# A change to a kernel

A Trainium2 kernel in raw Bass. Each change is traced through the code before it is run; then its result is given, and at the end why.

## The inputs

From the reference program:

~~~python
kernel_name = 'mk_cond_resid_d4_seqx_r4_e2dbf8'
~~~

The reference program's inputs, by name, type and shape:

~~~text
x: float32 [64, 64, 512]
itok_B_1_198: int32 [64]
itok_Bx257_0_4111: int32 [64, 257]
itok_B_37_3939: int32 [64]
itok_B_0_15: int32 [64]
itok_B_0_6: int32 [64]
L0_cond_weights: float32 [200, 64, 64]
L1_cond_Wq: float32 [512, 512]
L1_cond_Wk: float32 [256, 512]
L1_cond_Wv: float32 [256, 512]
L1_cond_Wo: float32 [512, 512]
L1_cond_q_norm_scale: float32 [64]
L1_cond_k_norm_scale: float32 [64]
L1_cond_k_blocks: float32 [4112, 4, 16, 64]
L1_cond_v_blocks: float32 [4112, 4, 16, 64]
L2_cond_W: float32 [16, 512, 512]
L2_cond_b: float32 [16, 512]
L3_cond_W: float32 [512, 512]
L3_cond_A: float32 [8, 16, 512]
L3_cond_Bm: float32 [8, 512, 16]
L3_cond_scalings: float32 [8]
~~~

## The kernel

This version passes the check below. Parts that the changes do not touch are left out, as marked.

~~~python
from contextlib import ExitStack
import concourse.bass as bass
from concourse import mybir
F32 = mybir.dt.float32
I32 = mybir.dt.int32
F32R = mybir.dt.float32r
BF16 = mybir.dt.bfloat16
ALU = mybir.AluOpType
ACT = mybir.ActivationFunctionType
AXX = mybir.AxisListType.X
NB, T, D = 64, 64, 512
PAIRS = NB // 2
P = 128
KC = D // P
H, G, HD = 8, 4, 64
GP = G // 2
BLOCK, NBLK, NPOOL = 16, 257, 4112
WINDOW = 256
SCALE = 256.0 ** -0.5
EPS = 1e-6
SLOTS = 21
SPAN = SLOTS * BLOCK
CH = SPAN // 3
NCH = 3
WSLOTS = 5
NW = NB * WSLOTS
SLOT_MAX = NBLK - SLOTS
RUNS, WRUNS = NBLK - SLOTS + 1, NBLK - WSLOTS + 1
MSPLIT = 512 // (2 * BLOCK)
A_MAX = (NBLK * BLOCK - T) - BLOCK * SLOT_MAX
MASKW = SPAN + A_MAX
BIG = float(1 << 17)
NEG = -1e30
KVW = 2 * G * HD
E, NA, RANK, S0 = 16, 8, 16, 200
BD_CLEARED = 3
IDENT_MADE = 5
N_CONST = 19
SPLACE = NB * SLOTS // 3
SPER = SLOTS // 3
SHIFTW = CH + (SPER - 1) * BLOCK
EARLY = 8
PI = 3.141592653589793
C1, C2 = 6.28125, 0.0019353071795864769
MAGIC = 12582912.0
class Pair:
    def __init__(self, i, par):
        self.i, self.par, self.n = i, par, i * 2 + par
    def move(self, by):
        return Pair(self.i + (self.par + by) // 2, (self.par + by) % 2)
def at(tile, per_tile, i):
    return tile * per_tile + (i + 1)
def wait(eng, sem, value):
    if isinstance(value, int) and value <= 0:
        return
    eng.wait_ge(sem, value)
def wait_all(eng, passed, *pairs):
    for sem, value in pairs:
        wait(eng, sem, value)
    eng.sem_inc(passed, 1)
def exact_products(mm, out, pairs, start, stop):
    todo = [(l, r) for lh, ll, rh, rl in pairs for l, r in ((lh, rh), (lh, rl), (ll, rh))]
    for i, (l, r) in enumerate(todo):
        last = mm(out, l, r, start=start and i == 0, stop=stop and i == len(todo) - 1)
    return last
def build(nc, t, out):
    ctx = ExitStack()
    with ctx:
        def sb(name, shape, dt=F32):
            return ctx.enter_context(nc.sbuf_tensor(name, shape, dt))
        def sem(name):
            return ctx.enter_context(nc.semaphore(name))
        bank = [ctx.enter_context(nc.psum_tensor(f"bank{i}", [P, 512], F32)) for i in range(8)]
        x1_d = nc.dram_tensor("x1_scratch", [PAIRS, P, D], F32).ap()
        qt_d = nc.dram_tensor("qt_scratch", [PAIRS, P, D], F32).ap()
        kv_d = nc.dram_tensor("kv_scratch", [NB * T, KVW], F32).ap()
        tab_d = nc.dram_tensor("tab_scratch", [NB, SLOTS], F32).ap()
        tabw_d = nc.dram_tensor("tabw_scratch", [NB, WSLOTS], F32).ap()
# ... lines 79 to 92 left out
        KVE = sb("KVE", [CH, 2 * NCH * KVW])
        idxs_e = sb("idxs_e", [CH, 2, 2 * NCH], I32)
        QT = sb("QT", [P, 2, KC, T])
        NWL = KC * D * 2 + KC * P + D
        wlh = sb("wlh", [P, NWL], F32R)
        wll = sb("wll", [P, NWL], F32R)
        def late(tile, which):
            a, n = {"wo": (0, D), "w3": (KC * D, D), "a": (2 * KC * D, P), "b": (2 * KC * D + KC * P, D)}[which]
            k = 1 if which == "b" else KC
            return tile[:, a:a + k * n].rearrange("p (k n) -> p k n", k=k)
        s_const = sem("const_ready")
        s_small = sem("small_in")
        s_tabg = sem("page_numbers_in")
        s_posin = sem("positions_in")
        s_pass_pool = sem("pool_passed")
        s_pass_dve = sem("dve_passed")
        s_prep = sem("prep_step")
        s_wqkv = [sem(f"wqkv_in{k}") for k in range(KC)]
        s_wlate = sem("late_weights_in")
        s_tabout = sem("tables_out")
        s_tabin = sem("tables_back")
        s_cnt = sem("counts_ready")
        s_lw = sem("writers_ready")
        s_placed = sem("writers_placed")
        s_idx = sem("indices_ready")
        s_arg = sem("angles_ready")
        s_sin = sem("sines_ready")
        s_cond = sem("cond_in")
        s_ve = sem("values_out_of_psum")
        s_wqh = sem("wqkv_high")
        s_wq = sem("wqkv_split")
        s_wlh = sem("late_high")
        s_wl = sem("late_split")
        s_xth = sem("x1t_high")
        s_sum = sem("rotation_summed")
        s_rsum = sem("rotation_half")
        s_ri = sem("norm_ready")
        s_xin = sem("x_in")
        s_bd = sem("w0_block_ready")
        s_l0 = sem("l0_done")
        s_x1 = sem("x1_ready")
        s_xtp = sem("x1_turned")
        s_xt = sem("x1t_ready")
        s_qps = sem("q_done")
        s_kvps = sem("kv_done")
        s_qe = sem("q_copied")
        s_kve = sem("kv_copied")
        s_var = sem("variance_ready")
        s_sd = sem("deviation_ready")
        s_rope = sem("rope_step")
        s_qr = sem("rotated_ready")
        s_kr = sem("keys_rotated")
        s_krl = sem("last_keys_rotated")
        s_qtp = sem("q_turned")
        s_qt = sem("qt_ready")
        s_x1o = sem("x1_out")
        s_qto = sem("qt_out")
        s_kvo = sem("kv_out")
        s_reg_e = [sem(f"gather_args{i}") for i in range(2)]
        s_old_e = [sem(f"kv_old{i}") for i in range(2)]
        s_new_e = [sem(f"kv_new{i}") for i in range(2)]
        pa = ExitStack()
        with pa:
            def sa(name, shape, dt=F32):
                return pa.enter_context(nc.sbuf_tensor(name, shape, dt))
            wlr = sa("wlr", [P, NWL])
            wqkv = wlr[:, 0:KC * 1024].rearrange("p (k n) -> p k n", k=KC)
            wqh = sa("wqh", [P, KC, 1024], F32R)
            wql = sa("wql", [P, KC, 1024], F32R)
            bd = sa("bd", [P, P])
            X = sa("X", [P, D])
            X1 = sa("X1", [P, D])
            XTH = sa("XTH", [P, KC, P], F32R)
            XTL = sa("XTL", [P, KC, P], F32R)
            QK = sa("QK", [P, H + G, HD])
            SQ = sa("SQ", [P, H + G, HD])
            RT = sa("RT", [P, H + G, HD])
            SW = sa("SW", [P, H + G, HD])
            KVR = sa("KVR", [P, KVW])
            QR = sa("QR", [P, H, HD])
            ss = sa("ss", [P, H + G])
            var = sa("var", [P, H + G])
            sd = sa("sd", [P, H + G])
            ri = sa("ri", [P, H + G])
            riL = sa("riL", [P, G])
            tab1 = sa("tab1", [P, 2, PAIRS, HD])
            tab2 = sa("tab2", [P, 2, PAIRS, HD])
            inv = sa("inv", [P, HD // 2])
            nsc = sa("nsc", [P, 2, HD])
            nscn = sa("nscn", [P, 2, HD])
            kvb = sa("kvb", [P, PAIRS], I32)
            cond = sa("cond", [1, NB], I32)
            pos = sa("pos", [P, PAIRS])
            trig = sa("trig", [P, 5, PAIRS, HD // 2])
            ang, tr, trk = trig[:, 0], trig[:, 1:3], trig[:, 3:5]
            kvi = sa("kvi", [NB, 1], I32)
            kvf = sa("kvf", [NB, 1])
            ti = sa("ti", [NB, 1], I32)
            si = sa("si", [NB, 1], I32)
            slot0 = sa("slot0", [NB, 1])
            slotw = sa("slotw", [NB, 1])
            rw = sa("rw", [NB, 1])
            kri = sa("kri", [1, NB], I32)
            krf = sa("krf", [1, NB])
            kr2 = sa("kr2", [1, NB], I32)
            kr3 = sa("kr3", [1, NB])
            i257 = sa("i257", [NB, NW], I32)
            f257 = sa("f257", [NB, NW])
            i80i = sa("i80i", [NB, WSLOTS * BLOCK], I32)
            u80 = sa("u80", [NB, WSLOTS * BLOCK])
            v80 = sa("v80", [NB, WSLOTS * BLOCK])
            c80 = sa("c80", [NB, WSLOTS, 2, BLOCK])
            uc = sa("uc", [NB, WSLOTS, 2, 2 * BLOCK], BF16)
            parts = sa("parts", [NB, NB * SLOTS], BF16)
            shiftf = sa("shiftf", [NB, SHIFTW])
# ... lines 208 to 215 left out
            tabi5 = sa("tabi5", [NB, WSLOTS], I32)
            v80b = sa("v80b", [NB, WSLOTS * BLOCK], BF16)
            later = sa("later", [NB, WSLOTS, NW], BF16)
            shared = KVE[0:NB, 0:(WSLOTS - 1) * NB * SLOTS // 2].bitcast(BF16)
# ... lines 220 to 223 left out
            flat = trig[0:NB, :, :, :].rearrange("p a b c -> p (a b c)")
            phys = flat[:, 0:SPAN].rearrange("p (m u) -> p m u", u=BLOCK)
            none, some = (trig[0:CH, 3 + i, :, :].rearrange("p b c -> p (b c)")[:, 0:NCH * NB] for i in range(2))
            ew, twb = wlr[0:NB, 0:NW], wlr[0:NB, NW:2 * NW]
# ... lines 228 to 234 left out
            N_SMALL = 6
            block = pa.enter_context(nc.Block())
            def bodies(eng, body, between={}):
                cuts = sorted({1, PAIRS - 3, PAIRS - 2, PAIRS - 1, PAIRS} | set(between))
                begin = 0
                for cut in cuts:
                    if cut + 1 - begin <= 2:
                        for p in range(begin, cut + 1):
                            body(p)
                    else:
                        with eng.Fori(begin, cut + 1) as p:
                            body(p)
                    begin = cut + 1
                    if cut in between:
                        between[cut]()
            def has_pair(q):
                return not isinstance(q, int) or 0 <= q < PAIRS
            def in_turn(*parts):
                def run():
                    for part in parts:
                        part()
                return run
            RTL, SWL = (X1[:, i * G * HD:(i + 1) * G * HD].rearrange("p (g d) -> p g d", g=G) for i in range(2))
            def is_last(p):
                return isinstance(p, int) and p == PAIRS - 1
            PREP = {}
            @block.vector
            def _(dve):
                n = [0]
                def step(ins, name=None):
                    n[0] += 1
                    ins.then_inc(s_prep, 1)
                    if name:
                        PREP[name] = n[0]
                    dve.wait_ge(s_prep, n[0])
# ... lines 270 to 272 left out
                def both(ins_of):
                    for k, turn in (0, 0.0), (1, 0.25):
                        n[0] += 1
                        ins_of(k, turn).then_inc(s_prep, 1)
                    dve.wait_ge(s_prep, n[0])
# ... lines 278 to 298 left out
                def tables(a, b):
                    hh = HD // 2
                    for q in range(2):
                        def w(tile, c):
                            return tile[:, q, c:c + hh].unsqueeze(1).to_broadcast([P, b - a, hh])
                        v.tensor_tensor(tab1[:, q, a:b, 0:hh], trk[:, 1, a:b], w(nsc, 0), ALU.mult)
                        v.tensor_tensor(tab1[:, q, a:b, hh:HD], trk[:, 1, a:b], w(nsc, hh), ALU.mult)
                        v.tensor_tensor(tab2[:, q, a:b, 0:hh], trk[:, 0, a:b], w(nsc, 0), ALU.mult)
                        step(v.tensor_tensor(tab2[:, q, a:b, hh:HD], trk[:, 0, a:b], w(nscn, hh), ALU.mult))
                def indices():
# ... lines 309 to 322 left out
                    yield
                    step(v.scalar_tensor_tensor(rw[:, :], slotw[:, :], -float(BLOCK), kvf[:, :], ALU.mult, ALU.add))
                    yield
                    step(v.scalar_tensor_tensor(krf[:, :], kr3[:, :], float(BLOCK), krf[:, :], ALU.mult, ALU.subtract))
                    yield
                    step(v.tensor_scalar(moff[:, :], krf[:, :], float(A_MAX), None, ALU.add))
# ... lines 329 to 372 left out
                    dve.wait_ge(s_cnt, 1)
                    beaten = bank[5][0:NB, 0:WSLOTS * BLOCK].rearrange("p (a b) -> p a b", a=WSLOTS)
                    for part in range(2):
                        step(v.scalar_tensor_tensor(uc[:, :, part, 0:BLOCK], beaten, 0.0, c80[:, :, part, :],
                                                    ALU.is_equal, ALU.mult), "uc")
                    yield
                    io = f257[:, 0:BLOCK].unsqueeze(1).to_broadcast([NB, SLOTS, BLOCK])
                    step(v.scalar_tensor_tensor(phys[:, :, :], tab21[:, :].unsqueeze(2).to_broadcast([NB, SLOTS, BLOCK]),
                                                float(BLOCK), io, ALU.mult, ALU.add))
                    yield
                    for n_ in range(3):
# ... lines 384 to 404 left out
                def first(q):
                    dve.wait_ge(s_xin, at(q, 16, 15))
                    dve.wait_ge(s_l0, at(q, 1, 0))
                    wait(dve, s_x1o, 16 * q)
                    wait(dve, s_xtp, q)
                    v.tensor_tensor(X1[:, :], bank[0][:, :], X[:, :], ALU.add).then_inc(s_x1, 1)
                def turned(q):
                    dve.wait_ge(s_xth, at(q, 1, 0))
                    v.tensor_tensor(XTL[:, :, :].rearrange("p a b -> p (a b)"), bank[1][:, :],
                                    XTH[:, :, :].rearrange("p a b -> p (a b)").bitcast(F32),
                                    ALU.subtract).then_inc(s_xt, 1)
                R = 5
                def rotated(p, a, b, q, which):
                    dst, tab = ((RT, tab1), (SW, tab2))[which - 1]
                    v.tensor_tensor(dst[:, a:b, :], QK[:, a:b, :],
                                    tab[:, q, bass.ds(p, 1), :].to_broadcast([P, b - a, HD]),
                                    ALU.mult).then_inc(s_rope, 1)
                def variance(a, b):
                    v.tensor_scalar(var[:, a:b], ss[:, a:b], 1.0 / HD, EPS, ALU.mult, ALU.add).then_inc(s_var, 1)
# ... lines 424 to 485 left out
                def split(high, low, raw):
                    return v.tensor_tensor(low, raw, high.bitcast(F32), ALU.subtract)
                def weight_low(k):
                    dve.wait_ge(s_wqh, k + 1)
                    split(wqh[:, k, :], wql[:, k, :], wqkv[:, k, :]).then_inc(s_wq, 1)
# ... lines 491 to 508 left out
                def go_on(n_steps, of=None):
                    def run():
                        for _ in range(n_steps):
                            next(of or work)
                    return run
                def more_tables(a, b):
                    def run():
                        dve.wait_ge(s_sin, 2)
                        tables(a, b)
                    return run
                def late_low(i):
                    def run():
                        dve.wait_ge(s_wlh, i + 1)
                        part = slice(i * 1024, (i + 1) * 1024)
                        split(wlh[:, part], wll[:, part], wlr[:, part]).then_inc(s_wl, 1)
                    return run
# ... lines 525 to 537 left out
            def _(sp):
                sp.dma_start(cond[:, :], t["cond"].rearrange("(o b) -> o b", o=1)).then_inc(s_cond, 16)
                sp.dma_start(X[:, :], x_v[0]).then_inc(s_xin, 16)
                def blocks(q):
                    numbers = [sp.value_load(cond[0:1, bass.ds(q * 2 + half, 1)], min_val=0, max_val=S0 - 1)
                               for half in range(2)]
                    wait(sp, s_l0, q)
                    for half, number in enumerate(numbers):
                        part = slice(half * T, (half + 1) * T)
                        sp.dma_start(bd[part, part], w0_v[bass.ds(number, 1)]).then_inc(s_bd, 16)
# ... lines 548 to 567 left out
                def store_qt(q):
                    sp.wait_ge(s_qt, at(q, 1, 0))
                    sp.dma_start(qt_d[bass.ds(q, 1)], QT[:, :, :, :].rearrange("p b c t -> p (b c t)")
                                 ).then_inc(s_qto, 16)
                def body(p):
# ... lines 573 to 581 left out
                    if has_pair(p - 1):
                        if is_last(p - 1):
                            sp.wait_ge(s_krl, 1)
                        else:
                            sp.wait_ge(s_kr, at(p - 1, 1, 0))
                        sp.wait_ge(s_ve, at(p - 1, 1, 0))
                        rows = X if is_last(p - 1) else KVR
                        sp.dma_start(kvd_v[bass.ds(p - 1, 1)], rows[:, :]).then_inc(s_kvo, 16)
                    if is_last(p - 1):
                        store_qt(p - 2)
                def tables_out():
                    sp.wait_ge(s_prep, PREP["tables"])
                    sp.dma_start(tab_d, tab21[:, :]).then_inc(s_tabout, 16)
                    sp.dma_start(tabw_d, tab5[:, :]).then_inc(s_tabout, 16)
                def tables_in():
                    sp.wait_ge(s_tabout, 32)
                    sp.dma_start(twb[:, :], tabw_d.rearrange("b s -> (b s)").partition_broadcast(NB)
                                 ).then_inc(s_tabin, 16)
                    sp.dma_start(trb[:, :, :].rearrange("p b s -> p (b s)"),
                                 tab_d.rearrange("b s -> (b s)").partition_broadcast(NB)).then_inc(s_tabin, 16)
                def late_weights(*loads):
                    def run():
                        sp.wait_ge(s_lw, 3)
                        for dst, src in loads:
                            sp.dma_start(dst, src).then_inc(s_wlate, 16)
                    return run
# ... lines 608 to 619 left out
            def _(pool):
                made = [0]
                def make(ins):
                    made[0] += 1
                    ins.then_inc(s_const, 1)
                    pool.wait_ge(s_const, made[0])
                def counting(tile, step, base, up):
                    make(nc.gpsimd.iota(tile, pattern=[[step, tile.shape[1]]], base=base, channel_multiplier=up))
# ... lines 628 to 638 left out
                make(nc.gpsimd.memset(mask[:, :], 0.0))
                make(nc.gpsimd.memset(uc[:, :, :, :], 0.0))
                make(nc.gpsimd.memset(shiftf[:, :], 0.0))
                for h, value in enumerate((float(T), 1.0)):
                    m = shiftf[2 * BLOCK * h:2 * BLOCK * (h + 1), :]
                    make(nc.gpsimd.affine_select(out=m, in_=m, compare_op=ALU.not_equal, fill=value,
                                                 base=(SPER - 1) * BLOCK, pattern=[[-1, SHIFTW]], channel_multiplier=1))
                for j in range(2):
                    m = mask[T * j:T * (j + 1), :]
                    make(nc.gpsimd.affine_select(out=m, in_=m, compare_op=ALU.is_ge, fill=NEG, base=A_MAX,
                                                 pattern=[[-1, MASKW]], channel_multiplier=1))
                    make(nc.gpsimd.affine_select(out=m, in_=m, compare_op=ALU.is_ge, fill=NEG,
                                                 base=WINDOW - 1 - A_MAX, pattern=[[1, MASKW]],
                                                 channel_multiplier=-1))
                assert made[0] == N_CONST
                def body(p):
                    if not has_pair(p) or is_last(p):
                        return
                    hh = HD // 2
                    g = nc.gpsimd
                    pool.wait_ge(s_rope, at(p, 5, 3))
                    g.tensor_tensor(RT[:, :, 0:hh], RT[:, :, 0:hh], SW[:, :, hh:HD], ALU.add).then_inc(s_rsum, 1)
                    pool.wait_ge(s_rsum, at(p, 1, 0))
                    g.tensor_tensor(RT[:, :, hh:HD], RT[:, :, hh:HD], SW[:, :, 0:hh], ALU.add).then_inc(s_sum, 1)
                    pool.wait_ge(s_sum, at(p, 1, 0))
                    pool.wait_ge(s_ri, at(p, 1, 0))
                    wait(pool, s_kvo, 16 * p)
                    g.tensor_tensor(KVR[:, 0:G * HD].rearrange("p (g d) -> p g d", g=G), RT[:, H:H + G, :],
                                    ri[:, H:H + G].unsqueeze(2).to_broadcast([P, G, HD]),
                                    ALU.mult).then_inc(s_kr, 1)
                    wait(pool, s_qtp, p)
                    g.tensor_tensor(QR[:, :, :], RT[:, 0:H, :], ri[:, 0:H].unsqueeze(2).to_broadcast([P, H, HD]),
                                    ALU.mult).then_inc(s_qr, 1)
                def pages():
                    pool.wait_ge(s_prep, PREP["rows"])
                    for out_, table, rows, runs in ((tabi21, "tab21", row21, RUNS), (tabi5, "tab5", row5, WRUNS)):
                        pool.indirect_dma_start(
                            out=out_[:, :], out_offset=None, in_=t[table],
                            in_offset=bass.IndirectOffsetOnAxis(ap=rows[:, 0:1], axis=0),
                            bounds_check=NB * runs - 1, oob_is_err=False).then_inc(s_tabg, 16)
                def first_rows(b, c):
                    def run():
                        if c == 0:
                            pool.wait_ge(s_idx, 1)
                            nc.gpsimd.tensor_copy(idxs_e[:, b, :], idxT[:, :, b:b + 1].rearrange("p a o -> p (a o)")
                                                  ).then_inc(s_reg_e[b], 1)
                            pool.wait_ge(s_reg_e[b], 1)
                        a = (b * NCH + c) * KVW
                        pool.indirect_dma_start(
                            out=KVE[:, a:a + KVW], out_offset=None, in_=t["pool"],
                            in_offset=bass.IndirectOffsetOnAxis(ap=idxs_e[:, b, c:c + 1], axis=0),
                            bounds_check=NPOOL * BLOCK - 1, oob_is_err=False).then_inc(s_old_e[b], 16)
                    return run
                early = {25: first_rows(0, 0), 26: in_turn(first_rows(0, 1), first_rows(0, 2))}
                early.update({27 + c: first_rows(1, c) for c in range(NCH)})
                bodies(pool, body, {9: pages} | early)
                pool.wait_ge(s_kvo, 16 * PAIRS)
                pool.wait_ge(s_old_e[0], 16 * NCH)
                for c in range(NCH):
                    pool.indirect_dma_start(
                        out=KVE[:, c * KVW:(c + 1) * KVW], out_offset=None, in_=kv_d,
                        in_offset=bass.IndirectOffsetOnAxis(ap=idxs_e[:, 0, NCH + c:NCH + c + 1], axis=0),
                        bounds_check=NB * T - 1, oob_is_err=False).then_inc(s_new_e[0], 16)
            @block.scalar
            def _(act):
                def copy(dst, src):
                    return nc.scalar.activation(dst, src, ACT.Copy)
                def turned(q):
                    act.wait_ge(s_xtp, at(q, 1, 0))
                    wait(act, s_kvps, q)
                    copy(XTH[:, :, :].rearrange("p a b -> p (a b)"), bank[1][:, :]).then_inc(s_xth, 1)
                for k in range(KC):
                    act.dma_start(wqkv[:, k, :], t["wqkv"][k * P:(k + 1) * P, :]).then_inc(s_wqkv[k], 16)
                for k in range(KC):
                    act.wait_ge(s_wqkv[k], 16)
                    copy(wqh[:, k, :], wqkv[:, k, :]).then_inc(s_wqh, 1)
                turned(0)
                def sines(turn, a, b):
                    act.wait_ge(s_arg, turn)
                    nc.scalar.activation(trk[:, :, a:b], tr[:, :, a:b], ACT.Sin).then_inc(s_sin, 1)
                sines(1, 0, EARLY)
                def late_high(i):
                    def run():
                        act.wait_ge(s_wlate, 16 * 5)
                        part = slice(i * 1024, (i + 1) * 1024)
                        copy(wlh[:, part], wlr[:, part]).then_inc(s_wlh, 1)
                    return run
                bq = bank[2][:, :].rearrange("p (h d) -> p h d", h=H)
                bk = bank[3][:, 0:G * HD].rearrange("p (g d) -> p g d", g=G)
                def keys_then_queries(p):
                    bk = bank[6][:, 0:G * HD].rearrange("p (g d) -> p g d", g=G)
                    act.wait_ge(s_kvps, p + 1)
                    act.wait_ge(s_rope, 5 * p)
                    copy(QK[:, H:H + G, :], bk)
                    nc.scalar.activation(SQ[:, H:H + G, :], bk, ACT.Square).then_inc(s_kve, 1)
                    act.wait_ge(s_x1, PAIRS)
                    copy(X[:, G * HD:KVW], bank[6][:, G * HD:KVW]).then_inc(s_ve, 1)
                    act.wait_ge(s_var, p + 1)
                    nc.scalar.activation(sd[:, H:H + G], var[:, H:H + G], ACT.Sqrt).then_inc(s_sd, 1)
                    act.wait_ge(s_qps, p + 1)
                    copy(QK[:, 0:H, :], bq)
                    nc.scalar.activation(SQ[:, 0:H, :], bq, ACT.Square).then_inc(s_qe, 1)
                    act.wait_ge(s_qto, 16 * (p - 1))
                    act.wait_ge(s_qtp, p)
                    copy(QT[:, :, :, :].rearrange("p b c t -> p c b t"),
                         bank[4][:, :].rearrange("p (c b t) -> p c b t", c=KC, b=2)).then_inc(s_qt, 1)
                    act.wait_ge(s_var, p + 2)
                    nc.scalar.activation(sd[:, 0:H], var[:, 0:H], ACT.Sqrt).then_inc(s_sd, 1)
                def body(p):
                    if is_last(p):
                        return keys_then_queries(p)
# ... lines 750 to 772 left out
            def _(pe):
                mm = nc.tensor.matmul
                def counts():
                    pe.wait_ge(s_prep, PREP["later"])
                    for i2 in range(WSLOTS):
                        for i in range(WSLOTS):
                            last = mm(bank[5][0:NB, i2 * BLOCK:(i2 + 1) * BLOCK],
                                      later[:, i, :].rearrange("p (b s) -> p b s", s=WSLOTS)[:, :, i2],
                                      v80b[:, i * BLOCK:(i + 1) * BLOCK], start=(i == 0), stop=(i == WSLOTS - 1))
                    last.then_inc(s_cnt, 1)
                def writers():
                    pe.wait_ge(s_prep, PREP["uc"])
                    for n in range(3):
                        for i in range(WSLOTS):
                            last = mm(bank[5 + n][0:NB, 0:SPLACE], uc[:, i, :, :].rearrange("p h u -> p (h u)"),
                                      mr[i][:, n * SPLACE:(n + 1) * SPLACE],
                                      start=(i == 0), stop=(i == WSLOTS - 1))
                        last.then_inc(s_lw, 1)
                def placed():
                    pe.wait_ge(s_prep, PREP["parts"])
                    by = parts[:, :].rearrange("p (b c j) -> p j c b", c=NCH, j=SPER)
                    out_ = bank[5][0:CH, 0:NCH * NB].rearrange("p (c b) -> p c b", c=NCH)
                    for j in range(SPER):
                        at_ = (SPER - 1 - j) * BLOCK
                        mm(out_, shift[:, at_:at_ + CH], by[:, j], start=(j == 0), stop=(j == SPER - 1))
                    flat_ = phys[:, :, :].rearrange("p a b -> p (a b)")
                    for c in range(NCH):
                        last = nc.tensor.transpose(bank[6][0:CH, c * NB:(c + 1) * NB], flat_[:, c * CH:(c + 1) * CH],
                                                   ident[0:NB, 0:NB])
                    last.then_inc(s_placed, 1)
                middle = {0: lambda: l0(1), 19: counts, 21: writers, 23: placed}
                def l0(q):
                    pe.wait_ge(s_xin, at(q, 16, 15))
                    pe.wait_ge(s_bd, at(q, 32, 31))
                    wait(pe, s_x1, q)
                    mm(bank[0][:, :], bd[:, :], X[:, :], start=True, stop=True).then_inc(s_l0, 1)
                def xt(q):
                    pe.wait_ge(s_x1, at(q, 1, 0))
                    wait(pe, s_xt, q)
                    for k in range(KC):
                        last = nc.tensor.transpose(bank[1][:, k * P:(k + 1) * P], X1[:, k * P:(k + 1) * P],
                                                   ident[:, :])
                    last.then_inc(s_xtp, 1)
                def keys_and_values(p):
                    if not is_last(p):
                        wait(pe, s_ve, p)
                    exact_products(mm, bank[6 if is_last(p) else 3][:, :], [(XTH[:, k, :], XTL[:, k, :], wqh[:, k, 512:1024],
                                                        wql[:, k, 512:1024]) for k in range(KC)],
                                   True, True).then_inc(s_kvps, 1)
# ... lines 822 to 842 left out
                        pe.wait_ge(s_qr, at(p - 1, 1, 0))
                        wait(pe, s_qt, p - 1)
                        for c in range(KC):
                            last = nc.tensor.transpose(bank[4][:, c * P:(c + 1) * P],
                                                       QR[:, 2 * c:2 * c + 2, :].rearrange("p a b -> p (a b)"),
                                                       ident[:, :])
                        last.then_inc(s_qtp, 1)
                def busy(n):
                    for _ in range(n):
                        mm(bank[6][:, 0:P], ident[:, :], ident[:, :], start=True, stop=True)
                pe.wait_ge(s_const, IDENT_MADE)
                busy(20)
                l0(0)
                busy(4)
                xt(0)
                busy(8)
                bodies(pe, body, {p: lambda: None for p in (18, 19, 20, 21, 22, 23)})
        pb = ExitStack()
        with pb:
            def sbt(name, shape, dt=F32):
                return pb.enter_context(nc.sbuf_tensor(name, shape, dt))
            KV = [KVE[:, i * NCH * KVW:(i + 1) * NCH * KVW].rearrange("p (c f) -> p c f", c=NCH) for i in range(2)]
            KV += [sbt(f"KV{i}", [CH, NCH, KVW]) for i in range(2, 4)]
            idxs = [idxs_e[:, i, :] for i in range(2)] + [sbt(f"idxs{i}", [CH, 2 * NCH], I32) for i in range(2, 4)]
            FM = [sbt(f"FM{i}", [P, SPAN]) for i in range(4)]
            QB = [sbt(f"QB{i}", [P, 2, KC, T]) for i in range(2)]
            KT = [sbt(f"KT{i}", [P, GP, SPAN]) for i in range(2)]
            SM = [sbt(f"SM{i}", [P, SPAN]) for i in range(2)]
            PR = [sbt(f"PR{i}", [P, SPAN]) for i in range(2)]
            PT = [sbt(f"PT{i}", [CH, NCH, P]) for i in range(2)]
            OTH = sbt("OTH", [P, KC, 2, T], F32R)
            OTL = sbt("OTL", [P, KC, 2, T], F32R)
            mx = sbt("mx", [P, 8])
            nb = sbt("nb", [P, 8])
            rs = sbt("rs", [P, 8])
            rinv = sbt("rinv", [P, 8])
            W2 = [[sbt(f"W2{i}{b}", [P, KC * D]) for b in range(2)] for i in range(2)]
            XB1 = sbt("XB1", [P, D])
            XB2 = sbt("XB2", [P, D])
            XB3 = sbt("XB3", [P, D])
            BB = sbt("BB", [P, D])
            XBB = sbt("XBB", [P, D])
            XO = sbt("XO", [P, D])
            XT2 = sbt("XT2", [P, KC, 2, T])
            XTH3 = sbt("XTH3", [P, KC, P], F32R)
            XTL3 = sbt("XTL3", [P, KC, P], F32R)
            XAM = sbt("XAM", [P, 2, T])
            XAH = sbt("XAH", [P, P], F32R)
            XAL = sbt("XAL", [P, P], F32R)
            s_reg = s_reg_e + [sem(f"gather_args{i}") for i in range(2, 4)]
            s_fm = [sem(f"window_mask_in{i}") for i in range(4)]
            s_old = s_old_e + [sem(f"kv_old{i}") for i in range(2, 4)]
            s_new = s_new_e + [sem(f"kv_new{i}") for i in range(2, 4)]
            s_qin = [sem(f"qt_in{i}") for i in range(2)]
            s_x1in = sem("x1_in")
            s_w2in = [[sem(f"w2_in{i}{b}") for b in range(2)] for i in range(2)]
            s_ost = sem("out_stored")
            s_ktp = sem("keys_turned")
            s_kt = sem("kt_ready")
            s_s = sem("scores_done")
            s_mx = sem("max_ready")
            s_m = sem("masked_ready")
            s_e = sem("probs_ready")
            s_ptp = sem("probs_turned")
            s_pt = sem("pt_ready")
            s_pv = sem("pv_done")
            s_rinv = sem("sums_inverted")
            s_pn = sem("probs_normalised")
            s_oth = sem("ot_high")
            s_ot = sem("ot_ready")
            s_o = sem("o_done")
            s_x2 = sem("x2_ready")
            s_x2p = sem("x2_turned")
            s_xt2 = sem("x2t_ready")
            s_bb = sem("bias_rows_in")
            s_xbb = sem("bias_added")
            s_l2 = sem("l2_done")
            s_x3 = sem("x3_ready")
            s_x3p = sem("x3_turned")
            s_xt3h = sem("x3t_high")
            s_xt3 = sem("x3t_ready")
            s_xa = sem("xa_done")
            s_xam = sem("xa_masked")
            s_xah = sem("xa_high")
            s_xal = sem("xa_split")
            s_l3 = sem("l3_done")
            s_xo = sem("out_ready")
            block = pb.enter_context(nc.Block())
            def bodies(eng, body):
                for n in range(4):
                    body(Pair(n // 2, n % 2), True, n >= 1, n >= 2)
                with eng.Fori(2, PAIRS // 2 - 1) as i:
                    body(Pair(i, 0), True, True, True)
                    body(Pair(i, 1), True, True, True)
                for n in range(PAIRS - 2, PAIRS + 2):
                    body(Pair(n // 2, n % 2), n < PAIRS, n <= PAIRS, True)
            def last_dense(p):
                return isinstance(p, int) and p == PAIRS
            def last_pair(pr):
                return isinstance(pr.n, int) and pr.n == PAIRS - 1
            @block.gpsimd
            def _(pool):
                def places(pr, b):
                    k, n = 2 * pr.par + b, pr.n * 2 + b
                    wait_all(pool, s_pass_pool, (s_new[k], 16 * NCH * pr.i))
                    nc.gpsimd.tensor_copy(idxs[k][:, :], idxT[:, :, bass.ds(n, 1)].rearrange("p a o -> p (a o)")
                                          ).then_inc(s_reg[k], 1)
                def body(pr, attention, dense, adapted):
                    if not attention:
                        return
                    p = pr.n
                    def used(b):
                        return 8 * (p - 2) + 4 * (b + 1)
                    def held(b):
                        k = 2 * pr.par + b
                        wait_all(pool, s_pass_pool, (s_pv, used(b)), (s_reg[k], at(pr.i, 1, 0)))
                        for c in range(NCH):
                            pool.indirect_dma_start(
                                out=KV[k][:, c, :], out_offset=None, in_=t["pool"],
                                in_offset=bass.IndirectOffsetOnAxis(ap=idxs[k][:, c:c + 1], axis=0),
                                bounds_check=NPOOL * BLOCK - 1, oob_is_err=False).then_inc(s_old[k], 16)
                    def fresh(b):
                        k = 2 * pr.par + b
                        wait_all(pool, s_pass_pool, (s_old[k], at(pr.i, 16 * NCH, 16 * NCH - 1)))
                        for c in range(NCH):
                            pool.indirect_dma_start(
                                out=KV[k][:, c, :], out_offset=None, in_=kv_d,
                                in_offset=bass.IndirectOffsetOnAxis(ap=idxs[k][:, NCH + c:NCH + c + 1], axis=0),
                                bounds_check=NB * T - 1, oob_is_err=False).then_inc(s_new[k], 16)
                    first = isinstance(p, int) and p == 0
                    if not first:
                        held(0)
                        places(pr, 1)
                        fresh(0)
                        held(1)
                    else:
                        fresh(1)
                    if not last_pair(pr):
                        places(pr.move(1), 0)
                    if not first:
                        fresh(1)
                bodies(pool, body)
            @block.sync
            def _(sp):
                def queries(pr):
                    wait(sp, s_s, 8 * (pr.n - 1))
                    sp.dma_start(QB[pr.par][:, :, :, :].rearrange("p b c t -> p (b c t)"),
                                 qt_d[bass.ds(pr.n, 1)]).then_inc(s_qin[pr.par], 16)
                def store(q):
                    sp.wait_ge(s_xo, at(q, 1, 0))
                    sp.dma_start(out_v[bass.ds(q, 1)], XO[:, :]).then_inc(s_ost, 16)
                def windows(pr):
                    for b in range(2):
                        k, n = 2 * pr.par + b, pr.n * 2 + b
                        m0 = sp.value_load(moff[0:1, bass.ds(n, 1)], min_val=0, max_val=A_MAX)
                        wait(sp, s_mx, 8 * (pr.n - 2) + 4 * (b + 1))
                        sp.dma_start(FM[k][:, :], mask[:, bass.ds(m0, SPAN)]).then_inc(s_fm[k], 16)
                queries(Pair(0, 0))
                windows(Pair(0, 0))
                def body(pr, attention, dense, adapted):
                    p = pr.n
                    def landed(b):
                        ahead = pr.move(1 + b)
                        if not (isinstance(p, int) and ahead.n >= PAIRS):
                            wait(sp, s_old[2 * ahead.par + 1 - b], at(ahead.i, 16 * NCH, 16 * NCH - 1))
                    def weights(b):
                        e = sp.value_load(eid[0:1, bass.ds(p * 2 + b, 1)], min_val=0, max_val=E - 1)
                        wait(sp, s_l2, p - 1)
                        landed(b)
                        sp.dma_start(W2[pr.par][b][:, :], w2_v[bass.ds(e, 1)]).then_inc(s_w2in[pr.par][b], 16)
                    def bias_rows():
                        numbers = [sp.value_load(eid[0:1, bass.ds(p * 2 + b, 1)], min_val=0, max_val=E - 1)
                                   for b in range(2)]
                        wait(sp, s_xbb, p)
                        for b, e in enumerate(numbers):
                            sp.dma_start(BB[b * T:(b + 1) * T, :], b2_v[bass.ds(e, 1)]).then_inc(s_bb, 16)
                    if isinstance(p, int) and p == 0:
                        sp.wait_ge(s_new[1], 16 * NCH)
                    if attention:
                        weights(0)
                    if adapted:
                        store(p - 2)
                    if not attention:
                        return
                    wait(sp, s_x2, p)
                    sp.dma_start(XB1[:, :], x1_d[bass.ds(p, 1)]).then_inc(s_x1in, 16)
                    if isinstance(p, int) and p == 0:
                        sp.wait_ge(s_qto, 16 * PAIRS)
                    if not last_pair(pr):
                        queries(pr.move(1))
                        windows(pr.move(1))
                    bias_rows()
                    weights(1)
                bodies(sp, body)
                sp.wait_ge(s_ost, 16 * PAIRS)
            @block.scalar
            def _(act):
                def copy(dst, src):
                    return nc.scalar.activation(dst, src, ACT.Copy)
                def keys(pr, b, gp):
                    act.wait_ge(s_ktp, at(pr.n, 4, 2 * b + gp))
                    copy(KT[b][:, gp, :], bank[4][:, 0:SPAN]).then_inc(s_kt, 1)
                def exp(p, u):
                    act.wait_ge(s_m, at(p, 8, u))
                    wait(act, s_ptp, p * 8 + u - 1)
                    nc.scalar.activation(PR[u % 2][:, :], SM[u % 2][:, :], ACT.Exp, bias=nb[:, u:u + 1],
                                         scale=SCALE, accum_out=rs[:, u:u + 1]).then_inc(s_e, 1)
                def probs(p, u):
                    act.wait_ge(s_ptp, at(p, 8, u))
                    wait(act, s_pv, p * 8 + u - 1)
                    copy(PT[u % 2][:, :, :].rearrange("p c t -> p (c t)"),
                         bank[2 + u % 2][0:CH, 0:NCH * P]).then_inc(s_pt, 1)
                def heads(p, b):
                    act.wait_ge(s_pv, at(p, 8, 4 * b + 3))
                    wait(act, s_o, p)
                    copy(OTH[:, :, b, :], bank[5][:, 0:256].rearrange("p (c t) -> p c t", c=KC)).then_inc(s_oth, 1)
                def body(pr, attention, dense, adapted):
# ... lines 1060 to 1086 left out
                    if attention:
# ... lines 1088 to 1091 left out
                        if not last_pair(pr):
                            keys(pr.move(1), 0, 0)
                            keys(pr.move(1), 0, 1)
                keys(Pair(0, 0), 0, 0)
                keys(Pair(0, 0), 0, 1)
                bodies(act, body)
            @block.vector
            def _(dve):
                v = nc.vector
                def low(dst, exact, high):
                    return v.tensor_tensor(dst, exact, high.bitcast(F32), ALU.subtract)
                def masked(pr, u):
                    p, k = pr.n, 2 * pr.par + u // 4
                    wait_all(dve, s_pass_dve, (s_fm[k], at(pr.i, 16, 15)), (s_e, p * 8 + u - 1), (s_s, at(p, 8, u)))
                    v.tensor_tensor_reduce(out=SM[u % 2][:, :], in0=bank[u % 2][:, 0:SPAN], in1=FM[k][:, :],
                                           scale=1.0, scalar=-3e38, op0=ALU.add, op1=ALU.max,
                                           accum_out=mx[:, u:u + 1]).then_inc(s_mx, 1)
                    dve.wait_ge(s_mx, at(p, 8, u))
                    v.tensor_scalar(nb[:, u:u + 1], mx[:, u:u + 1], -SCALE, None, ALU.mult).then_inc(s_m, 1)
                def norm(p, j):
                    dve.wait_ge(s_e, at(p, 8, 2 * j + 1))
                    v.reciprocal(rinv[:, 2 * j:2 * j + 2], rs[:, 2 * j:2 * j + 2]).then_inc(s_rinv, 1)
                    dve.wait_ge(s_rinv, at(p, 4, j))
                    for g2 in range(2):
                        v.tensor_scalar(PR[g2][:, :], PR[g2][:, :], rinv[:, 2 * j + g2:2 * j + g2 + 1], None,
                                        ALU.mult).then_inc(s_pn, 1)
                def heads(p, b):
                    dve.wait_ge(s_oth, at(p, 2, b))
                    low(OTL[:, :, b, :], bank[5][:, 0:256].rearrange("p (c t) -> p c t", c=KC),
                        OTH[:, :, b, :]).then_inc(s_ot, 1)
                def x3(q):
                    dve.wait_ge(s_l2, at(q, 1, 0))
                    v.tensor_tensor(XB3[:, :], bank[6][:, :], XBB[:, :], ALU.add).then_inc(s_x3, 1)
                def out_sum(r, of):
                    dve.wait_ge(s_l3, at(r, 1, 0))
                    dve.wait_ge(s_x3, at(r, 1, 0))
                    wait(dve, s_ost, 16 * r)
                    v.tensor_tensor(XO[:, :], bank[of][:, :], XB3[:, :], ALU.add).then_inc(s_xo, 1)
                def body(pr, attention, dense, adapted):
# ... lines 1131 to 1142 left out
                    if adapted:
                        dve.wait_ge(s_xa, at(r, 1, 0))
                        v.tensor_tensor(XAM[:, :, :], bank[1 if last_dense(p) else 7][:, 0:P].rearrange("p (b t) -> p b t", b=2),
                                        adapt[:, bass.ds(r * 2, 2)].unsqueeze(2).to_broadcast([P, 2, T]),
                                        ALU.mult).then_inc(s_xam, 1)
# ... lines 1148 to 1186 left out
            def _(pe):
# ... lines 1188 to 1190 left out
                def turn_x(tile, s_done):
                    for k in range(KC):
                        last = nc.tensor.transpose(bank[7][:, k * P:(k + 1) * P], tile[:, k * P:(k + 1) * P],
                                                   ident[:, :])
                    last.then_inc(s_done, 1)
                def keys(pr, b, gp):
                    k = 2 * pr.par + b
                    if gp == 0:
                        pe.wait_ge(s_new[k], at(pr.i, 16 * NCH, 16 * NCH - 1))
                    for c in range(NCH):
                        last = nc.tensor.transpose(bank[4][:, c * CH:(c + 1) * CH],
                                                   KV[k][:, c, gp * P:(gp + 1) * P], ident[0:CH, 0:CH])
                    last.then_inc(s_ktp, 1)
                def scores(pr, j):
                    p, b, gp = pr.n, j // 2, j % 2
                    if j == 0:
                        pe.wait_ge(s_qin[pr.par], at(pr.i, 16, 15))
                    pe.wait_ge(s_kt, at(p, 4, j))
                    wait(pe, s_mx, p * 8 + 2 * j)
                    for g2 in range(2):
                        rows = slice(g2 * HD, (g2 + 1) * HD)
                        mm(bank[g2][:, 0:SPAN],
                           QB[pr.par][rows, b, 2 * gp:2 * gp + 2, :].rearrange("p c t -> p (c t)"),
                           KT[b][rows, gp, :], start=True, stop=True).then_inc(s_s, 1)
                def turn(p, u):
                    pe.wait_ge(s_pn, at(p, 8, u))
                    wait(pe, s_pt, p * 8 + u - 1)
                    for c in range(NCH):
                        last = nc.tensor.transpose(bank[2 + u % 2][0:CH, c * P:(c + 1) * P],
                                                   PR[u % 2][:, c * CH:(c + 1) * CH], ident[:, :])
                    last.then_inc(s_ptp, 1)
                def values(pr, j):
# ... lines 1223 to 1226 left out
                    for c in range(NCH):
                        for g2 in range(2):
                            g = 2 * gp + g2
                            last = mm(bank[5][g2 * HD:(g2 + 1) * HD, gp * P:(gp + 1) * P],
                                      KV[2 * pr.par + b][:, c, (G + g) * HD:(G + g + 1) * HD], PT[g2][:, c, :],
                                      start=(c == 0), stop=(c == NCH - 1))
                            if c == NCH - 1:
                                last.then_inc(s_pv, 1)
                def output(q, a, b):
                    if a == 0:
                        pe.wait_ge(s_ot, at(q, 2, 1))
                    tok = [x[:, :, :, :].rearrange("p c b t -> p c (b t)") for x in (OTH, OTL)]
                    last = exact_products(mm, bank[7][:, :], [(tok[0][:, c, :], tok[1][:, c, :], wo_h[:, c, :],
                                                               wo_l[:, c, :]) for c in range(a, b)], a == 0, b == KC)
                    if b == KC:
                        last.then_inc(s_o, 1)
                def expert(pr, a, b):
# ... lines 1244 to 1246 left out
                    for k in range(a, b):
                        for half in range(2):
                            if k == 0:
                                pe.wait_ge(s_w2in[pr.par][half], at(pr.i, 16, 15))
                            last = mm(bank[6][half * T:(half + 1) * T, :], XT2[:, k, half, :],
                                      W2[pr.par][half][:, k * D:(k + 1) * D], start=(k == 0), stop=(k == KC - 1),
                                      skip_group_check=True)
                    if b == KC:
                        last.then_inc(s_l2, 1)
                x3t = [(XTH3[:, k, :], XTL3[:, k, :]) for k in range(KC)]
                def adapter(r, of):
                    pe.wait_ge(s_xt3, at(r, 1, 0))
                    exact_products(mm, bank[of][:, 0:P], [(a_h[:, k, :], a_l[:, k, :], *x3t[k]) for k in range(KC)],
                                   True, True).then_inc(s_xa, 1)
                def adapted_sum(r, of):
                    pe.wait_ge(s_xal, at(r, 1, 0))
                    exact_products(mm, bank[of][:, :], [(XAH[:, :], XAL[:, :], b_h[:, 0, :], b_l[:, 0, :])],
                                   False, True).then_inc(s_l3, 1)
                def busy(n):
                    for _ in range(n):
                        mm(bank[2][:, 0:P], ident[:, :], ident[:, :], start=True, stop=True)
                def last_output(before):
# ... lines 1269 to 1278 left out
                    turn_x(XB2, s_x2p)
                    dense3(2, KC, False, 0)
                    adapted_sum(r, 0)
                    expert(before, 0, KC)
                    busy(4)
                def dense3(a, b, start, of=6):
                    exact_products(mm, bank[of][:, :], [(*x3t[k], w3_h[:, k, :], w3_l[:, k, :]) for k in range(a, b)],
                                   start, False)
                def body(pr, attention, dense, adapted):
                    p, q, r = pr.n, pr.n - 1, pr.n - 2
                    before, more = pr.move(-1), attention and not last_pair(pr)
                    if last_dense(p):
                        return last_output(before)
# ... lines 1292 to 1313 left out
                    if adapted:
                        dense3(2, KC, False)
                        adapted_sum(r, 6)
                    if attention:
# ... lines 1318 to 1343 left out
                    if more:
                        pe.wait_ge(s_kt, at(p, 4, 3))
                        keys(pr.move(1), 0, 0)
                    if dense:
                        expert(before, 2, KC)
                    if more:
                        pe.wait_ge(s_kt, at(p + 1, 4, 0))
                        keys(pr.move(1), 0, 1)
                keys(Pair(0, 0), 0, 0)
                pe.wait_ge(s_kt, 1)
                keys(Pair(0, 0), 0, 1)
                bodies(pe, body)
def kernel(**inputs):
# ... lines 1357 to 1364 left out
    wo = a["L1_cond_Wo"].reshape(D, H, HD)[:, order].reshape(D, H * HD)
    def rows(pool):
        return pool.transpose(0, 2, 1, 3).reshape(NPOOL * BLOCK, G * HD)
    half = HD // 2
    arrays = {
# ... lines 1370 to 1383 left out
        "woT": wo.T,
        "pool": np.concatenate([rows(a["L1_cond_k_blocks"]), rows(a["L1_cond_v_blocks"])], axis=1),
        "w2": a["L2_cond_W"].reshape(E, KC, P, D).transpose(0, 2, 1, 3).reshape(E * P, KC * D),
        "b2": a["L2_cond_b"],
# ... lines 1388 to 1391 left out
    arrays = {k: np.ascontiguousarray(v) for k, v in arrays.items()}
    nc = bacc.Bacc("TRN2", target_bir_lowering=False, num_devices=1)
    t = {k: nc.dram_tensor(f"in_{k}", v.shape, mybir.dt.from_np(v.dtype), kind="ExternalInput").ap()
         for k, v in arrays.items()}
    out = nc.dram_tensor("out_dram", (NB * T, D), F32, kind="ExternalOutput").ap()
# ... lines 1397 to 1400 left out
~~~

## The check

Each version is built for the chip and then run in the instruction-level simulator with its race detector on. The run must end, and the outputs must be finite and agree with the reference within bounds. A version can fail by a data race, a semaphore race, a deadlock, NaN or inf, wrong values, a read of memory that it has not written, or a refusal by the build. The simulator fills memory that was never written with NaN and refuses most reads of bytes that still belong to an earlier tile.

## Change 1, to the kernel above

~~~diff
--- before.py
+++ after.py
@@ -955,7 +955,9 @@
                         return 8 * (p - 2) + 4 * (b + 1)
                     def held(b):
                         k = 2 * pr.par + b
-                        wait_all(pool, s_pass_pool, (s_pv, used(b)), (s_reg[k], at(pr.i, 1, 0)))
+                        ahead = pr if b else pr.move(-1)
+                        wait_all(pool, s_pass_pool, (s_pv, used(b)), (s_reg[k], at(pr.i, 1, 0)),
+                                 (s_new[2 * ahead.par + 1 - b], at(ahead.i, 16 * NCH, 16 * (NCH - 1) - 1)))
                         for c in range(NCH):
                             pool.indirect_dma_start(
                                 out=KV[k][:, c, :], out_offset=None, in_=t["pool"],
~~~

### Trace

1. One hunk, in `held(b)` of the second block's gpsimd body. It adds `ahead = pr if b else pr.move(-1)` and a third pair to the `wait_all`: `s_new[2 * ahead.par + 1 - b]` with value `at(ahead.i, 16 * NCH, 16 * (NCH - 1) - 1)`. No buffer, bank, shape or access pattern changes. The semaphores touched are `s_new[0..3]`, which only gain a waiter.

2. The numbers. `at(tile, per_tile, i)` is `tile * per_tile + i + 1`, so with NCH = 3 the value is 48·ahead.i + 31 + 1 = 48·ahead.i + 32. The other waits on these semaphores are 48·i in `places`, 48·i + 48 in the PE's `keys`, and `16 * NCH` in the sync body at p = 0. Each is a full group of three DMAs; the new value is two thirds of a group.

3. Which semaphore each call picks. For b = 1, `ahead` is `pr`, index 2·par: the group of `fresh(0)` in the same body. For b = 0, `ahead` is the previous pair, index 2·par' + 1: the previous body's `fresh(1)`. First trips: p = 0 skips `held` and issues `fresh(1)` on `s_new[1]`. At p = 1 (i = 0, par = 1), `held(0)` waits `s_new[1] >= 32`, then `held(1)` waits `s_new[2] >= 32`.

4. Does `move(-1)` work inside the loop? For par 0, (0-1)//2 = -1 and (0-1)%2 = 1, giving Pair(i-1, 1) and value 48(i-1) + 32 on `s_new[3]`. At i = 5 that is 224; the group runs from 192 to 240. For par 1 it gives Pair(i, 0) on `s_new[1]`. The last pair, n = 31, i = 15, par 1, waits `s_new[1] >= 752` in `held(0)` and `s_new[2] >= 752` in `held(1)`. Indices stay within 0..3.

5. Can the new wait block for ever? The order in the body is `held(0)`, `places(pr, 1)`, `fresh(0)`, `held(1)`, `places(next, 0)`, `fresh(1)`. Each awaited group has been issued earlier on this queue, and its own waits are passed before issue. The group in step 3 for p = 1 needs nothing from the PE afterwards. DMA completion alone satisfies the wait, so no cycle arises. For `s_new[0]`, the first block's closing gathers supply the first 48, so the count at i = 1 is 80 out of 96 and also consistent.

6. Does `wait_all` change another count? It still does a single `eng.sem_inc(passed, 1)` per call, however many pairs it receives. `s_pass_pool` therefore advances as before.

7. What can meet the value 32 above the base? `fresh(b)` issues its three gathers in a row: `for c in range(NCH): ... .then_inc(s_new[k], 16)`, with no wait between them. All three can be in flight on one semaphore when `held` waits. The Trainium skill's DMA page says that a DMA runs on up to 16 engines finishing independently, each posting its own +1, and that two DMAs in flight sharing one semaphore let the later one's early completions fill the earlier one's count.

8. Take the group at p = 1: `s_new[2]` starts at 0 and the third gather can contribute before the first two are complete. For instance 12 + 10 + 10 = 32 meets the wait with none of the three finished. The threshold is reachable by different sets of increments, so the wait identifies no particular DMA. Does sharing the gpsimd queue order them? The same page says DMAs on one engine or queue are not ordered in completion. That does not close the question.

9. Could an earlier group confuse the older waits too? `places` waits for `(s_new[k], 16 * NCH * pr.i)`, a full multiple, before index refills, so groups of one semaphore do not overlap. Full-group waits are met only by all 48 increments. The fault is confined to the partial value.

10. Does any data rest on the partial wait? `held` writes `KV[k]`, protected by `(s_pv, used(b))`, and reads `idxs[k]`, protected by `s_reg[k]`. The new semaphore belongs to the other buffer, and the PE still waits for the full 48 in `keys`. Values and memory ordering are therefore unaffected: the wait only delays.

11. Weighing. Deadlock, addressing and data hazards close by steps 4, 5 and 10. What remains is a wait at 48·i + 32 on a semaphore carrying three unordered DMAs of 16. It is present from p = 1 onwards, and the check runs with the race detector, which covers waits that different increments can meet. The forecast is a semaphore race, first at the `s_new[1]` wait in `held(0)` of p = 1 or at the `s_new[2]` wait that follows.

Verdict before the run: it fails with a semaphore race (chance of passing: 10 in 100).

### Result

The version failed with a semaphore race.

~~~text
SemaphoreRace: Pool (I-2573) waits for semaphore $156 kv_new1 >= 32, which can be met by Pool (I-2562) (incremented it to 16), Pool (I-2565) (incremented it to 32) and also by Pool (I-2565) (incremented it to 32), Pool (I-2568) (incremented it to 48): on hardware the wait may pass after either.
~~~

## Trying a fix

Steps 7 and 8 found it: `kv_new1 >= 32` is the wait of `held(0)` at p = 1, and I-2562, I-2565 and I-2568 are the three gathers of `fresh(1)` at p = 0. The wait must count all 48.

~~~diff
--- before.py
+++ after.py
@@ -958,5 +958,5 @@
                         ahead = pr if b else pr.move(-1)
                         wait_all(pool, s_pass_pool, (s_pv, used(b)), (s_reg[k], at(pr.i, 1, 0)),
-                                 (s_new[2 * ahead.par + 1 - b], at(ahead.i, 16 * NCH, 16 * (NCH - 1) - 1)))
+                                 (s_new[2 * ahead.par + 1 - b], at(ahead.i, 16 * NCH, 16 * NCH - 1)))
                         for c in range(NCH):
                             pool.indirect_dma_start(
~~~

The value becomes 48·ahead.i + 48, which only the complete group can meet; the semaphore's next group is issued later on the same gpsimd queue, so no later increment can stand in. `s_new[0]` at i = 1 needs 96: 48 from the first block plus 48 from `fresh(0)`. Every awaited gather is already issued, so no cycle forms. The remaining risk is a second fault that the first one hid, such as the loop's value at `ahead.i` = i - 1, and it weighs little. Chance of passing: 94 in 100.

The patched version passed the check.

The pass confirms that a wait for all 48 of a group is unambiguous and closes no cycle; the patched version was not run on a chip. The patch cures the fault and keeps the pacing that the change added. It gives up the overlap of `held` with the last 16 of the group's 48 increments, which may come from any of the three gathers. No other printed wait on `s_new` or `s_old` stops inside a group, so none there needs mending.

## Why change 1 failed

The rule comes from the Trainium skill's DMA page: engines finish a DMA independently, and DMAs in flight on one semaphore can fill each other's counts. Before the change, the printed waits on `s_new` used whole groups: 48·i in `places`, 48·i + 48 in `keys`, and `16 * NCH` in the sync body.

On a chip the wait may pass before the first two gathers land, but no data rests on it. By the code only the checker objects; the failing version on a chip is not run.

The trace in hindsight. The forecast was right. Steps 7 and 8 decided it, and they hold. Step 11 named the wait in `held(0)` of p = 1 as one of its two candidates, and the message bears that one out. The result settles that the checker objects to a partial count even where, as step 10 found, no data depends on it. The failing run did not test the absence of a deadlock in step 5; the patched version waits for more on the same semaphores and still ends, which agrees with it. Step 2's list of the other waits on `s_new` covers the printed lines only; no other step needed a left-out line to reach the forecast.

To carry over. When a wait is added on a semaphore that several DMAs raise without waits between them, check that its value is a whole group's total; a value inside the group can be met by different DMAs, even if the wait only paces the queue.
